# A change to a kernel

A Trainium2 kernel in raw Bass. Each change is traced through the code before it is run; then its result is given, and at the end why.

## The inputs

From the reference program:

~~~python
kernel_name = 'mk_conv_attn_hybrid_d2_conv_nchw768_r4_b6fe8a'
~~~

The reference program's inputs, by name, type and shape:

~~~text
x: float32 [4, 192, 16, 16]
L0_conv_w1: float32 [2, 8, 24, 24]
L0_conv_b1: float32 [2, 8, 24]
L0_conv_w2: float32 [2, 8, 24, 24]
L0_conv_b2: float32 [2, 8, 24]
L1_attn_w_qkv: float32 [192, 576]
L1_attn_b_qkv: float32 [576]
L1_attn_w_proj: float32 [192, 192]
L1_attn_b_proj: float32 [192]
L1_ffn_w_gate: float32 [192, 16]
L1_ffn_expert_bias: float32 [16]
L1_ffn_wg: float32 [16, 192, 384]
L1_ffn_wu: float32 [16, 192, 384]
L1_ffn_wd: float32 [16, 384, 192]
L1_ffn_swg: float32 [192, 384]
L1_ffn_swu: float32 [192, 384]
L1_ffn_swd: float32 [384, 192]
~~~

## The kernel

This version passes the check below. Parts that the changes do not touch are left out, as marked.

~~~python
from contextlib import ExitStack
import numpy as np
import concourse.bass as bass
from concourse import mybir
F32 = mybir.dt.float32
BF16 = mybir.dt.bfloat16
F16 = mybir.dt.float16
F32R = mybir.dt.float32r
I32 = mybir.dt.int32
U32 = mybir.dt.uint32
ALU = mybir.AluOpType
ACT = mybir.ActivationFunctionType
AX = mybir.AxisListType
B, C, H, W = 4, 192, 16, 16
N = H * W
TOK = B * N
NT = TOK // 128
CH = C // 2
WF = W // 2 + 1
MODES = H * WF
MA = 80
# ... lines 22 to 28 left out
HPT = HEADS // 2
SCALE = HD ** -0.5
E, TOPK, FF = 16, 2, 384
FC = FF // 128
TILE = 128
TILES = (TOK * TOPK + E * (TILE - 1)) // TILE
# ... lines 35 to 44 stand in the diff
HALVES = (range(0, NT // 2), range(NT // 2, NT))
NORM_PARTS = (range(0, NT - 2), range(NT - 2, NT))
WQ = 4 * 128 + C
BIAS_SET = 5
MEMBER_STEP = 5 + 2 * NT + 3
def constants():
    h, w = np.meshgrid(np.arange(H), np.arange(W), indexing="ij")
    k1, k2 = np.meshgrid(np.arange(H), np.arange(WF), indexing="ij")
    turn = (np.outer(h.ravel(), k1.ravel()) % H) / H + (np.outer(w.ravel(), k2.ravel()) % W) / W
    angle = 2 * np.pi * turn
    forward = np.concatenate([np.cos(angle), -np.sin(angle)], 1) / np.sqrt(N)
    twice = np.where((k2.ravel() == 0) | (k2.ravel() == W // 2), 1.0, 2.0)[:, None]
    real, imag = twice * np.cos(angle).T / np.sqrt(N), -twice * np.sin(angle).T / np.sqrt(N)
    order = np.arange(N).reshape(N // 4, 4).T.ravel()
    inverse = np.zeros((128, 3, N))
    inverse[:MA, 0], inverse[:MA, 2] = real[:MA, order], imag[:MA, order]
    inverse[:MB, 1], inverse[64:64 + MB, 1] = real[MA:, order], imag[MA:, order]
    p = np.arange(128)
    masks = np.stack([(p // HD == h) | (p == CH + h) for h in range(HPT)], 1) * 1.0
    f = np.concatenate([
        forward.reshape(2, 128, 2 * MODES).transpose(1, 0, 2).reshape(128, -1),
# ... lines 66 to 74 stand in the diff
    g = np.concatenate([before, np.ones((128, 128)), upto[:, :E]], 1)
    return f, g.astype(mybir.dt.np(BF16))
F_FWD = 0
# ... lines 78 to 87 stand in the diff
        def sb(name, shape, dt=F32):
            return ctx.enter_context(nc.sbuf_tensor(name, shape, dt))
# ... lines 90 to 104 stand in the diff
        shared_dn = sb("shared_dn", [128, DN])
        tok = sb("tok", [128, NT, C])
        tok_b = sb("tok_b", [128, NT, C])
        with nc.sbuf_tensor("rounded", [128, E * GU + EXTRA], F32R) as rounded:
            pass
        with nc.sbuf_tensor("before_split", [128, E * GU + EXTRA - SPLIT], F32), nc.sbuf_tensor("split", [128, SPLIT], F32R) as split:
            pass
        main = sb("main", [128, E * GU + EXTRA])
        at = [(E - LATE) * GU]
        def carve(cols, start=None):
            at[0] = (at[0] if start is None else start) + cols
            assert at[0] <= E * GU + EXTRA, at[0]
            return main[:, at[0] - cols:at[0]]
# ... lines 118 to 163 left out
        wproj = carve(3 * C).rearrange("p (j n) -> p j n", j=3)
        bproj = carve(C)
        x2T = carve(B * 2 * N, E * GU).rearrange("p (b k n) -> p b k n", b=B, k=2)
        xhat2 = carve(NT * C).rearrange("p (t c) -> p t c", t=NT)
        assert at[0] <= after_xT
        carve(0, after_xT)
# ... lines 170 to 177 stand in the diff
        temporary = at[0]
        logit = carve(NT * E).rearrange("p (t e) -> p t e", t=NT)
        prob = carve(NT * E).rearrange("p (t e) -> p t e", t=NT)
        small = carve(NT * 4).rearrange("p (s t) -> p s t", s=4)
        top = carve(NT * 8).rearrange("p (t k) -> p t k", t=NT)
        top_i = carve(NT * 8).bitcast(U32).rearrange("p (t k) -> p t k", t=NT)
        top_f = carve(NT * TOPK).rearrange("p (t k) -> p t k", t=NT)
        chosen = carve(NT * TOPK * E).rearrange("p (t k e) -> p t k e", t=NT, k=TOPK)
# ... lines 186 to 191 stand in the diff
        tile_f = carve(NT * TOPK)
        count_i = carve(128).bitcast(I32)
        padded_i = carve(128).bitcast(I32)
        padded = carve(64).bitcast(BF16)
        ended = carve(16).bitcast(BF16)
        is_part = carve(NT * TOPK * 64).bitcast(F16).rearrange("p (s q) -> p s q", s=NT * TOPK)
        is_tile = carve(NT * TOPK * 32).rearrange("p (s q) -> p s q", s=NT * TOPK)
        id_tile = carve(NT * TOPK * 16).bitcast(F16).rearrange("p (s q) -> p s q", s=NT * TOPK)
# ... lines 200 to 202 left out
        y_out = carve(2 * C).rearrange("p (s c) -> p s c", s=2)
        assert at[0] <= after_xT
        hidden = carve(2 * FF, temporary).rearrange("p (s f) -> p s f", s=2)
        assert at[0] <= E * GU + EXTRA - SPLIT
# ... lines 207 to 209 left out
        y_back = carve(NT * TOPK * C, 0).rearrange("p (t k c) -> p t k c", t=NT, k=TOPK)
        out_T = carve(B * 2 * N).rearrange("p (b k n) -> p b k n", b=B, k=2)
        gu_e = lambda e: main[0:CH, bass.ds(e * GU, GU)].rearrange("p (k f) -> p k f", k=2)
        gate_or_up_e = lambda e, m: gu_e(e)[:, :, m * FF:(m + 1) * FF]
        dn_e = lambda e: down_all[:, bass.ds(e * DN, DN)].rearrange("p (k c) -> p k c", k=FC)
        bank = [ctx.enter_context(nc.psum_tensor(f"bank{i}", [128, 512], F32)) for i in range(8)]
        names = """ld_fwd ld_const ld_w1 ld_w2 ld_res ld_attn ld_qkv ld_shared ld_experts ld_late
        zeroed w_zeroed w_split bias_zeroed eps_set negated
        spec_done spec_act spec_dve hid_done hid_ready y_done y_clipped y_ready img_done img_ready
        tok_done tok_ready tok_b_ready stats_ready mv_ready std_ready rstd_ready xhat_ready
        xT_done xT_high xT_low qk_done v_done q_high q_low k_high k_low k_masked_pool k_masked_dve v_ready smax_done smax_ready rT_done qmax_ready
# ... lines 221 to 227 stand in the diff
        S = {n: sem(n) for n in names}
        ld_pix = [sem(f"ld_pix{b}") for b in range(B)]
        gathered = [sem(f"gathered{p}") for p in range(2)]
        y_stored = [sem(f"y_stored{p}") for p in range(2)]
        back = [sem(f"back{i}") for i in range(NT)]
        block = ctx.enter_context(nc.Block())
# ... lines 234 to 240 stand in the diff
            used = engine.value_load(used_i[0:1, 0:1], min_val=SURE, max_val=TILES)
            with engine.Fori(SURE // 2, PAIRS - 1) as i:
# ... lines 243 to 259 stand in the diff
            upto = lambda v: max(0, min(12, -(-12 * (v - 3) // 7)))
            return range(upto(u), upto(u + 1)) if b + 1 < B else range(0)
        def spectrum_units():
            for pair in range(2):
                for b in range(2 * pair, 2 * pair + 2):
                    yield bank[(3 * pair + b % 2) % 4][0:MA, 0:2 * C], y_low[0:MA, b].rearrange("p q r c -> p (q r c)")
                yield bank[(3 * pair + 2) % 4][:, 0:2 * C], y_high[:, 2 * pair:2 * pair + 2, :].rearrange("p b c -> p (b c)")
# ... lines 267 to 278 left out
        def _(sp):
            sp.dma_start(fwd, a["tables_f32"][:, F_FWD:F_INV].rearrange("p (k m) -> p k m", k=2)).then_inc(S["ld_fwd"], 16)
            for b in (1, 3):
                load_pixels(sp, b)
            sp.wait_ge(S["zeroed"], 3)
            load_blocks(sp, w2, a["w2"], S["ld_w2"])
            sp.dma_start(w2[GC:GC + 1, :, :, :], a["b2"].rearrange("r n o -> r (n o)").rearrange("r (q c) -> q r c", c=GC).unsqueeze(0)).then_inc(S["ld_w2"], 16)
            sp.dma_start(inv, a["tables_f32"][:, F_INV:F_IDENT].rearrange("p (k n) -> p k n", k=3)).then_inc(S["ld_const"], 16)
            sp.dma_start(cf[:, :], a["tables_f32"][:, F_IDENT:]).then_inc(S["ld_const"], 16)
            sp.dma_start(cb[:, :], a["tables_bf16"]).then_inc(S["ld_attn"], 16)
            sp.dma_start(x_res, a["x"].rearrange("b c h w -> (b c h w)")
                         .rearrange("(q p f) -> p q f", q=2, p=128)).then_inc(S["ld_res"], 16)
            sp.wait_ge(S["w_zeroed"], 4)
            for m in range(2):
                for k in range(2):
                    sp.dma_start(wqkv_raw[0:CH, k, 256 * m:256 * m + 256].rearrange("p (t n) -> p t n", t=2)[:, :, 0:CH],
                                 a["w_qkv"][k * CH:(k + 1) * CH, m * C:(m + 1) * C].rearrange("p (t n) -> p t n", t=2)).then_inc(S["ld_qkv"], 16)
                sp.dma_start(wqkv_raw[CH:CH + 1, 1, 256 * m:256 * m + 256].rearrange("p (t n) -> p t n", t=2)[:, :, 0:CH],
                             a["b_qkv"][m * C:(m + 1) * C].rearrange("(t n) -> t n", t=2).unsqueeze(0)).then_inc(S["ld_qkv"], 16)
            sp.dma_start(wqkv_raw[0:CH, :, 512:WQ], a["w_qkv"][:, 2 * C:3 * C].rearrange("(k p) n -> p k n", k=2)).then_inc(S["ld_qkv"], 16)
            sp.dma_start(wqkv_raw[CH:CH + 1, 1, 512:WQ], a["b_qkv"][2 * C:3 * C].unsqueeze(0)).then_inc(S["ld_qkv"], 16)
            for r in range(4):
                sp.dma_start(wproj[32 * r:32 * r + HD, :, :],
                             a["w_proj"].rearrange("(j r d) n -> r d j n", r=4, d=HD)[r]).then_inc(S["ld_attn"], 16)
            sp.dma_start(bproj[:, :], a["b_proj"].partition_broadcast(128)).then_inc(S["ld_attn"], 16)
            sp.dma_start(wgate[0:CH, :, :], a["w_gate"].rearrange("(k p) n -> p k n", k=2)).then_inc(S["ld_attn"], 16)
            sp.dma_start(wgate[CH:CH + 1, 1, :], a["expert_bias"].unsqueeze(0)).then_inc(S["ld_attn"], 16)
            sg = shared_gu[0:CH, :].rearrange("p (k f) -> p k f", k=2)
            sp.dma_start(sg[:, :, 0:FF], a["swg"].rearrange("(k p) f -> p k f", k=2)).then_inc(S["ld_shared"], 16)
            sp.dma_start(sg[:, :, FF:], a["swu"].rearrange("(k p) f -> p k f", k=2)).then_inc(S["ld_shared"], 16)
            sp.dma_start(shared_dn[:, :].rearrange("p (k c) -> p k c", k=FC),
                         a["swd"].rearrange("(k p) c -> p k c", k=FC)).then_inc(S["ld_shared"], 16)
            for e in range(E - LATE):
                sp.dma_start(gu_e(e)[:, :, 0:FF], a["wg"][e].rearrange("(k p) f -> p k f", k=2)).then_inc(S["ld_experts"], 16)
# ... lines 313 to 322 stand in the diff
                                         ("pv_done", 3 * B, range(first + 10, E))):
                sp.wait_ge(S[wait], count)
# ... lines 325 to 341 stand in the diff
            sp.wait_ge(S["stored"], 16 * B)
        @block.gpsimd
        def _(pool):
            nc.gpsimd.memset(w1, 0.0).then_inc(S["zeroed"], 1)
            nc.gpsimd.memset(b1, 0.0).then_inc(S["zeroed"], 1)
# ... lines 347 to 351 left out
            nc.gpsimd.memset(wqkv_raw, 0.0).then_inc(S["w_zeroed"], 1)
            nc.gpsimd.memset(wproj, 0.0).then_inc(S["w_zeroed"], 1)
            nc.gpsimd.memset(wgate[:, :, :], 0.0).then_inc(S["w_zeroed"], 1)
            pool.wait_ge(S["w_zeroed"], 3)
            nc.gpsimd.memset(wqkv_raw[CH:CH + 1, 1, 256:512].rearrange("p (t n) -> p t n", t=2)[:, :, CH:CH + HPT], 1.0).then_inc(S["w_zeroed"], 1)
            pool.wait_ge(S["w_zeroed"], 4)
            nc.gpsimd.memset(shared_gu[CH:, :], 0.0).then_inc(S["w_zeroed"], 1)
            pool.wait_ge(S["w_zeroed"], 5)
# ... lines 360 to 365 left out
            nc.gpsimd.tensor_tensor(tok_b[:, :, :], tok[:, :, :],
                                    bproj[:, :].unsqueeze(1).broadcast_to([128, NT, C]), ALU.add).then_inc(S["tok_b_ready"], 1)
# ... lines 368 to 374 left out
            pool.wait_ge(S["k_masked_pool"], 3 * B)
            nc.gpsimd.memset(x2T[CH:, :, :, :], 0.0).then_inc(S["bias_zeroed"], 1)
            pool.wait_ge(S["bias_zeroed"], BIAS_SET + 1)
            nc.gpsimd.memset(x2T[CH:CH + 1, :, 1, :], 1.0).then_inc(S["bias_zeroed"], 1)
            for t in range(NT):
# ... lines 380 to 408 stand in the diff
                load_pixels(act, b)
            act.wait_ge(S["zeroed"], 5)
            load_blocks(act, w1, a["w1"], S["ld_w1"])
            with nc.allow_non_contiguous_dma(reason="a bias per channel"):
                for r in range(2):
                    act.dma_start(b1[IM * r:IM * r + GC, :], a["b1"][r].rearrange("n o -> (n o)").rearrange("(q p) -> p q", p=GC)).then_inc(S["ld_w1"], 16)
            for b in range(B):
                act.wait_ge(S["spec_done"], 2 * b + 1)
                act.activation(spec[:, 0:2, b * MODES:(b + 1) * MODES],
                               bank[2 * b % 4][:, 0:2 * MODES].rearrange("p (q m) -> p q m", q=2), ACT.Copy).then_inc(S["spec_act"], 1)
# ... lines 419 to 426 left out
            def token_major(s):
                pair, h = s // 2, s % 2
                act.wait_ge(S["tok_done"], s + 1)
                dst = tok[:, 4 * pair + h:4 * pair + h + 3:2, :].rearrange("p b (g i) -> p b g i", i=3)
                src = bank[s][:, 0:3 * 128].rearrange("p (i b g) -> p b g i", i=3, b=2)
                act.activation(dst, src, ACT.Copy).then_inc(S["tok_ready"], 1)
            def deviations(tiles, mv, std_sem):
                act.wait_ge(S[mv], tiles.stop)
                act.activation(std[:, tiles.start:tiles.stop], meanvar[:, tiles.start:tiles.stop, 1], ACT.Sqrt, bias=eps_col).then_inc(S[std_sem], 1)
            def xT_high(b):
                act.wait_ge(S["xT_done"], b + 1)
                act.activation(xT[0][0:CH, b, :, :], bank[4 + b][0:CH, :].rearrange("p (k n) -> p k n", k=2), ACT.Copy).then_inc(S["xT_high"], 1)
            def high_parts(b):
# ... lines 440 to 443 left out
                act.activation(k_all[0], bank[1][:, :].rearrange("p (t n) -> p t n", t=2), ACT.Copy).then_inc(S["k_high"], 1)
                if b >= 2:
                    act.wait_ge(S["st_done"], 12 * (b - 1))
                act.activation(q_sb[0][:, b % 2], bank[0][:, :].rearrange("p (t n) -> p t n", t=2), ACT.Copy).then_inc(S["q_high"], 1)
            def values(b):
                if b == 0:
                    act.wait_ge(S["bias_zeroed"], BIAS_SET)
                act.wait_ge(S["v_done"], b + 1)
                if b >= 2:
                    act.wait_ge(S["pv_done"], 3 * (b - 1))
                act.activation(v_sb[:, b % 2, :, :, 0:HD],
# ... lines 455 to 461 stand in the diff
                    act.wait_ge(S["hid_s_ready"], u - 1)
                act.activation(silu_s[u % 2], bank[shared_banks(u)[0]][:, :], ACT.Silu).then_inc(S["silu_s_ready"], 1)
            for s in range(2):
                token_major(s)
            deviations(HALVES[0], "mv_ready", "std_ready")
# ... lines 467 to 497 left out
            for u in range(FC):
                shared_silu(u)
            def columns_high(t, p):
# ... lines 501 to 503 left out
                act.activation(xgT[0][0:CH, p], bank[5][0:CH, 0:256].rearrange("p (k n) -> p k n", k=2), ACT.Copy).then_inc(S["xgT_high"], 1)
            def expert(t):
                return act.value_load(expert_i[0:1, bass.ds(t, 1)], min_val=0, max_val=E - 1)
            def gate_weights_high(t, p, e):
                if not (isinstance(t, int) and t < 2):
                    act.wait_ge(S["gate_done"], t - 1)
                act.activation(w_gate[0][0:CH, p], gate_or_up_e(e, 0), ACT.Copy).then_inc(S["w_gate_high"], 1)
            def up_weights_high(t, e):
                if not (isinstance(t, int) and t < 1):
                    act.wait_ge(S["up_done"], t)
                act.activation(w_up[0][0:CH], gate_or_up_e(e, 1), ACT.Copy).then_inc(S["w_up_high"], 1)
# ... lines 515 to 519 left out
            def hidden_columns(t):
# ... lines 521 to 523 left out
                act.activation(hiddenT, bank[4][:, 0:FF], ACT.Copy).then_inc(S["hT_ready"], 1)
            def step(t, p):
                ahead = not (isinstance(t, int) and t + 2 >= TILES)
# ... lines 527 to 529 left out
                if not (isinstance(t, int) and t + 1 >= TILES):
# ... lines 531 to 537 left out
            act.wait_ge(S["expert_ready"], 1)
# ... lines 539 to 546 left out
            step(0, 0)
            step(1, 1)
            act.wait_ge(S["expert_ready"], 2)
            loop_pairs(act, lambda t, p, half: step(t, p))
            act.activation(ended_act, eps_col, ACT.Copy).then_inc(S["loop_act"], 1)
            for u in range(FC, 2 * FC):
                shared_silu(u)
            for b in range(B):
                act.wait_ge(S["outT_done"], b + 1)
                act.activation(out_T[0:CH, b, :, :], bank[b][0:CH, :].rearrange("p (k n) -> p k n", k=2), ACT.Copy).then_inc(S["outT_ready"], 1)
        @block.vector
        def _(dve):
            vec = nc.vector
            vec.memset(eps_col, EPS).then_inc(S["eps_set"], 1)
            for b in range(B):
# ... lines 562 to 564 left out
                if b == 1:
                    for w, loaded, count in ((w1, "ld_w1", 10), (w2, "ld_w2", 9)):
                        dve.wait_ge(S[loaded], 16 * count)
                        vec.tensor_scalar(w[IM:, :, 0, :], w[IM:, :, 0, :], -1.0, None, ALU.mult).then_inc(S["negated"], 1)
            dve.wait_ge(S["ld_qkv"], 8 * 16)
            for cols, scale in ((slice(0, 256), SCALE), (slice(256, WQ), 1.0)):
                vec.tensor_scalar(wqkv[0][:, :, cols], wqkv_raw[:, :, cols], scale, None, ALU.mult).then_inc(S["w_split"], 1)
            dve.wait_ge(S["w_split"], 2)
            for cols, scale in ((slice(0, 256), SCALE), (slice(256, WQ), 1.0)):
                vec.scalar_tensor_tensor(wqkv[1][:, :, cols], wqkv_raw[:, :, cols], scale, wqkv[0][:, :, cols].bitcast(F32),
                                         ALU.mult, ALU.subtract).then_inc(S["w_split"], 1)
            for u, (v, dst) in enumerate(spectrum_units()):
                dve.wait_ge(S["y_done"], u + 1)
                c = clipped[0:v.shape[0], u % 2]
# ... lines 579 to 582 left out
            def add_input(z):
                pair, jj = z // 2, z % 2
                dve.wait_ge(S["img_done"], z + 1)
                vec.tensor_tensor(img[:, pair, 384 * jj:384 * jj + 384], bank[4 + z][:, 0:384],
                                  x_res[:, pair, 384 * jj:384 * jj + 384], ALU.add).then_inc(S["img_ready"], 1)
            def statistics(tiles, sem_stats, sem_mv, ready):
                for t in tiles:
                    ready(t)
                    vec.bn_stats(stats[:, t, :], tok[:, t, :]).then_inc(S[sem_stats], 1)
                for t in tiles:
                    dve.wait_ge(S[sem_stats], t + 1)
                    vec.bn_aggr(meanvar[:, t, :], stats[:, t, :]).then_inc(S[sem_mv], 1)
            def normal(tiles, dst, part, sem_std, sem_rstd, sem_out):
                dve.wait_ge(S[sem_std], part + 1)
                vec.reciprocal(rstd[:, tiles.start:tiles.stop], std[:, tiles.start:tiles.stop]).then_inc(S[sem_rstd], 1)
                dve.wait_ge(S[sem_rstd], part + 1)
                for t in tiles:
                    vec.tensor_scalar(dst[:, t, :], tok[:, t, :], meanvar[:, t, 0:1], rstd[:, t:t + 1],
                                      ALU.subtract, ALU.mult).then_inc(S[sem_out], 1)
# ... lines 602 to 629 left out
            def normalise(quad):
# ... lines 631 to 638 left out
                vec.tensor_tensor(o_sb[:, b % 2, j], bank[6 + s][:, 0:N], den[:, s], ALU.mult).then_inc(S["norm_ready"], 1)
            def add_attention(b):
# ... lines 641 to 643 left out
                vec.tensor_tensor(tok[:, 2 * b:2 * b + 2, :], tok_b[:, 2 * b:2 * b + 2, :],
                                  bank[5][:, 0:2 * C].rearrange("p (h c) -> p h c", h=2), ALU.add).then_inc(S["attn_ready"], 1)
            for z in range(3):
                add_input(z)
            for half in range(2):
                statistics(HALVES[half], "stats_ready", "mv_ready", lambda t: dve.wait_ge(S["tok_ready"], 2 * (t // 4) + t % 2 + 1))
                normal(HALVES[half], xhat, half, "std_ready", "rstd_ready", "xhat_ready")
                if half == 0:
# ... lines 652 to 658 left out
            for b in range(B):
# ... lines 660 to 664 left out
                for u in range(12):
# ... lines 666 to 670 left out
                    if u == 11 and b == B - 1:
                        normal(NORM_PARTS[0], xhat2, 0, "std2", "rstd2", "xhat2_ready")
# ... lines 673 to 677 left out
            normal(NORM_PARTS[1], xhat2, 1, "std2", "rstd2", "xhat2_ready")
            def shared_hidden(u):
                dve.wait_ge(S["silu_s_ready"], u + 1)
                dve.wait_ge(S["su_done"], u + 1)
                if u == FC:
                    dve.wait_ge(S["shared_done"], 2)
                vec.tensor_tensor(hid_s[:, u % FC, :], silu_s[u % 2], bank[shared_banks(u)[1]][:, :], ALU.mult).then_inc(S["hid_s_ready"], 1)
            def shared_rows(u):
                dve.wait_ge(S["shared_done"], u + 1)
                vec.tensor_tensor(tok_b[:, 2 * u:2 * u + 2, :], tok[:, 2 * u:2 * u + 2, :],
                                  bank[7 - u % 2][:, 0:2 * C].rearrange("p (h c) -> p h c", h=2), ALU.add).then_inc(S["shared_ready"], 1)
            steps = [0]
            def step(instruction):
# ... lines 691 to 693 left out
            def per_tile(x, n=E):
                return x.unsqueeze(2).broadcast_to([128, NT, n])
# ... lines 696 to 700 left out
            step(vec.tensor_reduce(small[:, 0, :], lg, AX.X, ALU.max))
            step(vec.tensor_tensor(logit, lg, per_tile(small[:, 0, :]), ALU.subtract))
            dve.wait_ge(S["exp_logit_ready"], 1)
            step(vec.reduce_sum(small[:, 1, :], prob, AX.X))
            step(vec.reciprocal(small[:, 2, :], small[:, 1, :]))
            step(vec.tensor_tensor(prob, prob, per_tile(small[:, 2, :]), ALU.mult))
# ... lines 707 to 711 left out
            dve.wait_ge(S["route"], steps[0])
            step(vec.tensor_copy(top_f, top_i[:, :, 0:TOPK]))
            step(vec.tensor_tensor(chosen, iota[:, 0:E].unsqueeze(1).unsqueeze(1).broadcast_to([128, NT, TOPK, E]),
                                   top_f.unsqueeze(3).broadcast_to([128, NT, TOPK, E]), ALU.is_equal))
            step(vec.tensor_tensor(member, chosen[:, :, 0, :], chosen[:, :, 1, :], ALU.add))
            assert steps[0] == MEMBER_STEP
# ... lines 718 to 728 stand in the diff
            step(vec.reduce_sum(slot_f.rearrange("p (t k) -> p t k", t=NT), at_slot, AX.X))
            step(vec.tensor_copy(slot_i, slot_f))
            step(vec.tensor_scalar(part_i, slot_i, TILE - 1, None, ALU.bitwise_and))
            step(vec.tensor_scalar(tile_i, slot_i, 7, None, ALU.logical_shift_right))
            step(vec.tensor_copy(part_f, part_i))
            step(vec.tensor_copy(tile_f, tile_i))
            dve.wait_ge(S["end_done"], 1)
            vec.tensor_tensor(ended[0:E, :], bank[4][0:E, 384:416], tile_start, ALU.is_le).then_inc(S["ended_ready"], 1)
            pairs = NT * TOPK
            vec.tensor_tensor(is_tile, iota[:, 0:32].unsqueeze(1).broadcast_to([128, pairs, 32]),
                              tile_f.unsqueeze(2).broadcast_to([128, pairs, 32]), ALU.is_equal).then_inc(S["is_tile_ready"], 1)
            vec.tensor_tensor(is_part, iota.unsqueeze(1).broadcast_to([128, pairs, 128]),
# ... lines 741 to 749 stand in the diff
            dve.wait_ge(S["used_ready"], 2)
            vec.tensor_copy(used_i[0:1, 0:1], tile_used[0:1, 0:1]).then_inc(S["expert_ready"], 1)
            def hidden_rows(t, p):
                dve.wait_ge(S["silu_ready"], t + 1)
                dve.wait_ge(S["up_done"], t + 1)
                if not (isinstance(t, int) and t < 2):
                    dve.wait_ge(S["hT_done"], t - 1)
                vec.tensor_tensor(hidden[:, p, :], silu[:, p, :], bank[2 + p][:, 0:FF], ALU.mult).then_inc(S["hidden_ready"], 1)
            def down_rows(t, p, half):
                dve.wait_ge(S["down_done"], t + 1)
                if not (isinstance(t, int) and t < 2):
                    dve.wait_ge(y_stored[p], 16 * half)
                vec.tensor_copy(y_out[:, p, :], bank[6][:, 0:C]).then_inc(S["y_out_ready"], 1)
            def expert(t):
                return dve.value_load(expert_i[0:1, bass.ds(t, 1)], min_val=0, max_val=E - 1)
# ... lines 765 to 774 left out
            def expert_step(t, p, half):
                ahead = not (isinstance(t, int) and t + 2 >= TILES)
# ... lines 777 to 780 left out
                if not (isinstance(t, int) and t + 1 >= TILES):
# ... lines 782 to 784 left out
                down_rows(t, p, half)
            dve.wait_ge(S["expert_ready"], 1)
# ... lines 787 to 796 left out
            hidden_rows(0, 0)
            up_weights_low(1, e1)
            expert_step(0, 0, 0)
            expert_step(1, 1, 0)
            dve.wait_ge(S["expert_ready"], 2)
# ... lines 802 to 808 stand in the diff
            for u in range(FC, 2 * FC):
                shared_hidden(u)
            dve.wait_ge(S["shared_ready"], 2)
            for t in range(NT // 2):
                mix(t)
# ... lines 814 to 819 left out
        def _(pe):
            mm, tr = nc.tensor.matmul, nc.tensor.transpose
# ... lines 822 to 848 left out
            for u, (dst, _) in enumerate(spectrum_units()):
                pair, k = u // 3, u % 3
                pe.wait_ge(S["hid_ready"], GROUPS * (pair + 1))
                if u >= 4:
                    pe.wait_ge(S["y_ready"], u - 3)
                for q in range(GROUPS):
                    if k < 2:
                        m = (2 * pair + k) * MODES
                        last = mm(dst[:, 2 * q * GC:2 * (q + 1) * GC], hid[:, q, m:m + MA], w2[:, q, :, :], start=True, stop=True)
                    else:
                        for bb in range(2):
                            m = (2 * pair + bb) * MODES + MA
# ... lines 861 to 865 left out
            def inverse(z):
                pair, jj = z // 2, z % 2
                pe.wait_ge(S["y_ready"], 3 * (pair + 1))
                if z == 0:
                    pe.wait_ge(S["hid_ready"], 8)
                for j in range(2):
                    for k in range(3):
                        for bb in range(2):
                            b, rows = 2 * pair + bb, slice(0, 128 if k == 1 else MA)
                            y = y_high[:, b, :] if k == 1 else y_low[0:MA, b, :, k // 2, :]
                            last = mm(bank[4 + z][64 * bb:64 * bb + 64, j * C:(j + 1) * C], inv[rows, k, (2 * jj + j) * 64:(2 * jj + j) * 64 + 64],
                                      y, start=(k == 0), stop=(k == 2))
                last.then_inc(S["img_done"], 1)
            def token_major(s):
                pair, h = s // 2, s % 2
                pe.wait_ge(S["img_ready"], 2 * (pair + 1))
                if s == 0:
                    pe.wait_ge(S["y_ready"], 6)
                for i in range(3):
                    last = tr(bank[s][:, 128 * i:128 * i + 128], img[:, pair, 256 * i + 128 * h:256 * i + 128 * h + 128], ident)
                last.then_inc(S["tok_done"], 1)
            def xhat_T(b):
# ... lines 888 to 890 left out
                for k in range(2):
                    for h in range(2):
                        last = tr(bank[4 + b][0:CH, 256 * k + 128 * h:256 * k + 128 * h + 128], xhat[:, 2 * b + h, k * CH:(k + 1) * CH], ident)
# ... lines 894 to 942 left out
            def maxima_rows(b):
# ... lines 944 to 950 left out
                for t in range(2):
                    for qh in range(2):
                        last = tr(bank[5][0:CH + HPT, t * N + 128 * qh:t * N + 128 * qh + 128], negmax[:, t, qh, :], ident)
# ... lines 954 to 1024 left out
            def shared_gate_up(u):
                half, f = u // FC, u % FC
                for m in range(2):
                    for b in range(2):
                        for k in range(2):
                            last = mm(bank[shared_banks(u)[m]][:, b * N:(b + 1) * N],
                                      shared_gu[:, k * 2 * FF + m * FF + 128 * f:k * 2 * FF + m * FF + 128 * f + 128],
                                      x2T[:, 2 * half + b, k, :], start=(k == 0), stop=(k == 1))
                    last.then_inc(S["su_done" if m else "sg_done"], 1)
            def shared_down(u):
                for h in range(2):
                    t = 2 * u + h
                    for f in range(FC):
                        last = mm(bank[7 - u % 2][:, h * C:(h + 1) * C], hid_s[:, f, 128 * (t % 4):128 * (t % 4) + 128],
                                  shared_dn[:, f * C:(f + 1) * C], start=(f == 0), stop=(f == FC - 1))
                last.then_inc(S["shared_done"], 1)
            def rank_and_count():
# ... lines 1042 to 1047 left out
                for t in range(NT - 1):
                    mm(rank[:, t + 1:, :], ones, member[:, t:t + 1, :].broadcast_to([128, NT - 1 - t, E]),
                       start=False, stop=False, skip_group_check=True)
            def base():
                pe.wait_ge(S["padded_ready"], 1)
                rank = bank[5][:, 0:NT * E].rearrange("p (t e) -> p t e", t=NT)
                mm(rank, padded[0:E, :], before[0:E, 0:E].unsqueeze(1).broadcast_to([E, NT, E]), start=False, stop=True,
                   skip_group_check=True).then_inc(S["base_done"], 1)
                mm(bank[4][0:E, 384:416], upto, padded[0:E, 0:32], start=True, stop=True).then_inc(S["end_done"], 1)
            def slot_tokens():
                pe.wait_ge(S["ended_ready"], 1)
                mm(bank[4][0:1, 448:480], ones[0:E, 0:1], ended[0:E, :], start=True, stop=True)
                pe.wait_ge(S["is_part_ready"], 1)
                pe.wait_ge(S["id_tile_ready"], 1)
                for s in range(NT * TOPK):
                    last = mm(bank[5][:, 128:160], is_part[:, s, :], id_tile[:, s, :], start=(s == 0), stop=(s == NT * TOPK - 1))
                last.then_inc(S["inv_done"], 1)
# ... lines 1065 to 1074 stand in the diff
                    for k in range(2):
                        last = mm(bank[4][:, t * E:(t + 1) * E], x2T[:, t // 2, k, 128 * (t % 2):128 * (t % 2) + 128],
                                  wgate[:, k, :], start=(k == 0), stop=(k == 1))
                last.then_inc(S["logits_done"], 1)
            pe.wait_ge(S["w_zeroed"], 5)
            pe.wait_ge(S["ld_shared"], 3 * 16)
            pe.wait_ge(S["ld_attn"], 8 * 16)
            attend(3 * B - 1)
# ... lines 1083 to 1092 stand in the diff
            gate_logits(NORM_PARTS[1])
            shared_gate_up(1)
            pe.wait_ge(S["attn_ready"], B)
            rank_and_count()
            pe.wait_ge(S["norm_ready"], 12)
            base()
            shared_gate_up(2)
            slot_tokens()
            pe.wait_ge(S["hid_s_ready"], FC)
            shared_down(0)
# ... lines 1103 to 1109 stand in the diff
                    pe.wait_ge(S["xgT_low"], t)
                for k in range(2):
                    last = tr(bank[5][0:CH, 128 * k:128 * k + 128], xg[:, p, k * CH:(k + 1) * CH], ident)
                last.then_inc(S["xg_done"], 1)
            def gate_up(t, p, m):
# ... lines 1115 to 1123 left out
            def hidden_T(t, p):
# ... lines 1125 to 1127 left out
                for f in range(FC):
                    last = tr(bank[4][:, 128 * f:128 * f + 128], hidden[:, p, 128 * f:128 * f + 128], ident)
                last.then_inc(S["hT_done"], 1)
            def down(t, e):
# ... lines 1132 to 1134 left out
                else:
                    pe.wait_ge(S["y_out_ready"], t)
                for f in range(FC):
                    last = mm(bank[6][:, 0:C], hiddenT[:, 128 * f:128 * f + 128], down_all[:, bass.ds(e * DN + f * C, C)],
                              start=(f == 0), stop=(f == FC - 1))
                last.then_inc(S["down_done"], 1)
            def expert(t):
                return pe.value_load(expert_i[0:1, bass.ds(t, 1)], min_val=0, max_val=E - 1)
            def step(t, p, half):
                more = not (isinstance(t, int) and t + 1 >= TILES)
# ... lines 1145 to 1147 left out
                if not (isinstance(t, int) and t + 2 >= TILES):
                    tokens_T(t + 2, p, half + 1)
# ... lines 1150 to 1157 left out
            step(0, 0, 0)
            step(1, 1, 0)
            pe.wait_ge(S["expert_ready"], 2)
            loop_pairs(pe, step)
            pe.wait_ge(S["loop_act"], 1)
            pe.wait_ge(S["loop_dve"], 1)
            for u in range(FC, 2 * FC):
                shared_gate_up(u)
            pe.wait_ge(S["hid_s_ready"], 2 * FC)
            shared_down(2)
            shared_down(3)
            for b in range(B):
                pe.wait_ge(S["mixed"], 2 * b + 2)
                for k in range(2):
                    for h in range(2):
                        last = tr(bank[b][0:CH, 256 * k + 128 * h:256 * k + 128 * h + 128], tok_b[:, 2 * b + h, k * CH:(k + 1) * CH], ident)
# ... lines 1174 to 1178 left out
def kernel(**inputs):
# ... lines 1180 to 1183 left out
    arrays = {k: np.ascontiguousarray(inputs[v]) for k, v in _NAMES.items()}
    arrays.update(tables_f32=tables[0], tables_bf16=tables[1])
    aps = {k: nc.dram_tensor(k, v.shape, mybir.dt.from_np(v.dtype), kind="ExternalInput").ap() for k, v in arrays.items()}
    out = nc.dram_tensor("out", [B, C, H, W], F32, kind="ExternalOutput").ap()
    program(nc, aps, out)
    return run_bass_kernel_spmd(nc, [arrays], core_ids=[0]).results[0]["out"]
~~~

## The check

Each version is built for the chip and then run in the instruction-level simulator with its race detector on. The run must end, and the outputs must be finite and agree with the reference within bounds. A version can fail by a data race, a semaphore race, a deadlock, NaN or inf, wrong values, a read of memory that it has not written, or a refusal by the build. The simulator fills memory that was never written with NaN and refuses most reads of bytes that still belong to an earlier tile.

## Change 1, to the kernel above

~~~diff
--- before.py
+++ after.py
@@ -35,10 +35,9 @@
 SURE = TOK * TOPK // TILE
 PAIRS = (TILES - 1) // 2
 assert SURE % 2 == 0 and TILES % 2 == 1
-SLOTS = TILES * TILE
 GU = 2 * 2 * FF
 DN = FC * C
-EXTRA = 13200
+EXTRA = 13240
 SPLIT = 2 * 2 * 2 * TILE + 3 * 2 * 2 * FF
 LATE = 14
 EPS = 1e-5
@@ -66,9 +65,10 @@
         inverse.reshape(128, -1),
         np.eye(128),
         np.tile(np.arange(128), (128, 1)),
-        p[:, None] + 128 * np.repeat(np.arange(NT), TOPK)[None, :],
+        TOPK * (p[:, None] + 128 * np.repeat(np.arange(NT), TOPK)[None, :]) + np.arange(NT * TOPK)[None, :] % TOPK + 1,
         masks,
         np.tile(128 * np.arange(32), (128, 1)),
+        TOK * TOPK + 1 + p[:, None],
     ], 1).astype(np.float32)
     before = (p[:, None] < p[None, :]) * 1.0
     upto = (p[:, None] <= p[None, :]) * 1.0
@@ -78,10 +78,11 @@
 F_INV = F_FWD + 2 * 2 * MODES
 F_IDENT = F_INV + 3 * N
 F_IOTA = F_IDENT + 128
-F_TOKEN = F_IOTA + 128
-F_MASK = F_TOKEN + NT * TOPK
+F_PAIR = F_IOTA + 128
+F_MASK = F_PAIR + NT * TOPK
 F_TILE0 = F_MASK + HPT
-F_ALL = F_TILE0 + 32
+F_SPARE = F_TILE0 + 32
+F_ALL = F_SPARE + 1
 def program(nc, a, out):
     ctx = ExitStack()
     with ctx:
@@ -90,15 +91,16 @@
         def sem(name):
             return ctx.enter_context(nc.semaphore(name))
         xhat_rows = nc.dram_tensor("xhat_rows", [TOK, C], F32).ap()
-        slot_rows = nc.dram_tensor("slot_rows", [SLOTS, C], F32).ap()
+        pair_rows = nc.dram_tensor("pair_rows", [TOK * TOPK + TILE, C], F32).ap()
         cf = sb("cf", [128, F_ALL - F_IDENT])
         cb = sb("cb", [128, 256 + E], BF16)
         table = lambda start, end: cf[:, start - F_IDENT:end - F_IDENT]
         ident = table(F_IDENT, F_IOTA)
-        iota = table(F_IOTA, F_TOKEN)
-        token_id = table(F_TOKEN, F_MASK)
+        iota = table(F_IOTA, F_PAIR)
+        pair_id = table(F_PAIR, F_MASK)
         mask = table(F_MASK, F_TILE0)
-        tile_start = table(F_TILE0, F_ALL)[0:E, :]
+        tile_start = table(F_TILE0, F_SPARE)[0:E, :]
+        spare_row = table(F_SPARE, F_ALL)
         before, ones, upto = cb[:, 0:128], cb[:, 128:256], cb[0:E, 256:256 + E]
         down_all = sb("down_all", [128, E * DN])
         shared_gu = sb("shared_gu", [128, GU])
@@ -170,8 +172,8 @@
         hid_s = carve(FC * 512).rearrange("p (f n) -> p f n", f=FC)
         silu_s = [carve(512) for _ in range(2)]
         weight = carve(NT * TOPK).rearrange("p (t k) -> p t k", t=NT)
-        slot_i = carve(NT * TOPK).bitcast(I32)
-        slot_token = carve(32).bitcast(U32)
+        slot_token = carve(32).bitcast(I32)
+        slot_pair = carve(32).bitcast(U32)
         expert_i = carve(32).bitcast(I32)
         used_i = carve(2).bitcast(I32)
         tile_used = carve(32)
@@ -186,6 +188,9 @@
         member = carve(NT * E // 2).bitcast(BF16).rearrange("p (t e) -> p t e", t=NT)
         at_slot = carve(NT * TOPK * E).rearrange("p (t k e) -> p t k e", t=NT, k=TOPK)
         slot_f = carve(NT * TOPK)
+        slot_i = carve(NT * TOPK).bitcast(I32)
+        pair_i = carve(32).bitcast(I32)
+        spare = carve(32)
         part_i = carve(NT * TOPK).bitcast(I32)
         tile_i = carve(NT * TOPK).bitcast(I32)
         part_f = carve(NT * TOPK)
@@ -221,7 +226,7 @@
         st_done exp_ready pv_done recip_ready den_ready norm_ready proj_done attn_ready
         stats2 mv2 std2 rstd2 xhat2_ready xhat2_stored x2T_done x2T_ready
         logits_done exp_logit_ready route rank_done count_done base_done end_done inv_done
-        padded_ready ended_ready is_part_ready is_tile_ready id_tile_ready expert_ready used_ready loop_act loop_dve rows_zeroed slot_token_ready
+        padded_ready ended_ready is_part_ready is_tile_ready id_tile_ready expert_ready used_ready loop_act loop_dve pair_ready slot_pair_ready slot_token_ready
         sg_done su_done silu_s_ready hid_s_ready shared_done shared_ready
         xg_done xgT_high xgT_low w_gate_high w_gate_low w_up_high w_up_low gate_done up_done silu_ready hidden_ready hT_done hT_ready down_done y_out_ready
         mixed half_mixed outT_done outT_ready stored""".split()
@@ -234,7 +239,7 @@
         def one_head_keys(engine, b, part, t):
             return engine.tensor_tensor(k_sb[part][:, b % 2, t], k_all[part][:, t, :].bitcast(F32).unsqueeze(1).broadcast_to([128, HPT, N]),
                                         mask.unsqueeze(2).broadcast_to([128, HPT, N]), ALU.mult)
-        def loop_pairs(engine, step, skipped=None):
+        def loop_pairs(engine, step):
             with engine.Fori(1, SURE // 2) as i:
                 step(2 * i, 0, i)
                 step(2 * i + 1, 1, i)
@@ -243,17 +248,13 @@
                 with engine.If(used > 2 * i):
                     step(2 * i, 0, i)
                     step(2 * i + 1, 1, i)
-                if skipped:
-                    with engine.Else():
-                        skipped(False)
             with engine.If(used > 2 * (PAIRS - 1)):
                 for t in range(2 * (PAIRS - 1), TILES):
                     step(t, t % 2, t // 2)
-            if skipped:
-                with engine.Else():
-                    skipped(True)
         def shared_banks(u):
-            return ((0, 2), (1, 3), (6, 7))[u % FC]
+            return ((1, 3), (0, 2), (6, 7))[u % FC]
+        def x2T_bank(b):
+            return bank[b == 1]
         def max_bank(n):
             return bank[2 + n % 3 if n < 12 else n % 2][:, :]
         def max_units(b, u):
@@ -313,10 +314,6 @@
                 sp.dma_start(gu_e(e)[:, :, FF:], a["wu"][e].rearrange("(k p) f -> p k f", k=2)).then_inc(S["ld_experts"], 16)
             for e in range(E):
                 sp.dma_start(dn_e(e), a["wd"][e].rearrange("(k p) c -> p k c", k=FC)).then_inc(S["ld_experts"], 16)
-            sp.wait_ge(S["w_zeroed"], 5)
-            for t in range(SURE, TILES, 2):
-                rows = slot_rows[t * TILE:min(t + 2, TILES) * TILE, :].rearrange("(p r) c -> p (r c)", p=128 - CH)
-                sp.dma_start(rows, shared_gu[CH:, 0:rows.shape[1]]).then_inc(S["rows_zeroed"], 16)
             first = E - LATE
             keys = [first + 2 + 4 * part + 2 * slot + e for slot in range(2) for part in range(2) for e in range(2)]
             for wait, count, experts in (("st_done", 12 * (B - 1), keys[:4]), ("st_done", 12 * B, keys[4:] + [first, first + 1]),
@@ -325,17 +322,11 @@
                 for e in experts:
                     sp.dma_start(gu_e(e)[:, :, 0:FF], a["wg"][e].rearrange("(k p) f -> p k f", k=2)).then_inc(S["ld_late"], 16)
                     sp.dma_start(gu_e(e)[:, :, FF:], a["wu"][e].rearrange("(k p) f -> p k f", k=2)).then_inc(S["ld_late"], 16)
-            def store(t, p):
-                sp.wait_ge(S["y_out_ready"], t + 1)
-                sp.dma_start(slot_rows[bass.ds(t * TILE, TILE), :], y_out[:, p, :]).then_inc(y_stored[p], 16)
-            def skipped(last):
-                sp.sem_inc(y_stored[0], 32 if last else 16)
-                sp.sem_inc(y_stored[1], 16)
-            sp.wait_ge(S["rows_zeroed"], 16 * -(-(TILES - SURE) // 2))
-            store(0, 0)
-            store(1, 1)
-            sp.wait_ge(S["expert_ready"], 2)
-            loop_pairs(sp, lambda t, p, half: store(t, p), skipped)
+            sp.wait_ge(y_stored[0], 16 * ((TILES + 1) // 2))
+            sp.wait_ge(y_stored[1], 16 * (TILES // 2))
+            for t in range(NT):
+                sp.dma_start(y_back[:, t].rearrange("p k c -> p (k c)"),
+                             pair_rows[TOPK * TILE * t:TOPK * TILE * (t + 1), :].rearrange("(p k) c -> p (k c)", k=TOPK)).then_inc(back[t], 16)
             for b in range(B):
                 sp.wait_ge(S["outT_ready"], b + 1)
                 sp.dma_start(out[b].rearrange("(k p) h w -> p k (h w)", k=2), out_T[0:CH, b]).then_inc(S["stored"], 16)
@@ -380,29 +371,53 @@
                 pool.wait_ge(S["xhat2_ready"], t + 1)
                 pool.dma_start(xhat_rows[128 * t:128 * t + 128, :], xhat2[:, t, :]).then_inc(S["xhat2_stored"], 16)
             pool.wait_ge(S["is_tile_ready"], 1)
-            nc.gpsimd.tensor_tensor(id_tile, is_tile, token_id.unsqueeze(2).broadcast_to([128, NT * TOPK, 32]), ALU.mult).then_inc(S["id_tile_ready"], 1)
+            nc.gpsimd.tensor_tensor(id_tile, is_tile, pair_id.unsqueeze(2).broadcast_to([128, NT * TOPK, 32]), ALU.mult).then_inc(S["id_tile_ready"], 1)
             pool.wait_ge(S["xhat2_stored"], 16 * NT)
             pool.wait_ge(S["slot_token_ready"], 1)
             def gather(t):
                 if t >= 2:
                     pool.wait_ge(S["xg_done"], t - 1)
                 pool.indirect_dma_start(xg[:, t % 2, :], None, xhat_rows,
-                                        bass.IndirectOffsetOnAxis(ap=slot_token[:, t:t + 1], axis=0)).then_inc(gathered[t % 2], 16)
-            for t in range(SURE + 2):
+                                        bass.IndirectOffsetOnAxis(ap=slot_token[:, t:t + 1].bitcast(U32), axis=0)).then_inc(gathered[t % 2], 16)
+            def scatter(t):
+                pool.wait_ge(S["y_out_ready"], t + 1)
+                pool.indirect_dma_start(pair_rows, bass.IndirectOffsetOnAxis(ap=slot_pair[:, t:t + 1], axis=0),
+                                        y_out[:, t % 2, :], None).then_inc(y_stored[t % 2], 16)
+            for t in range(4):
                 gather(t)
+            pool.wait_ge(S["slot_pair_ready"], 1)
+            for t in range(0, SURE - 2, 2):
+                for tt in (t, t + 1):
+                    gather(tt + 4)
+                    scatter(tt)
             pool.wait_ge(S["expert_ready"], 2)
             used = pool.value_load(used_i[0:1, 0:1], min_val=SURE, max_val=TILES)
-            for t in range(SURE + 2, TILES, 2):
-                with pool.If(used > t - 2):
-                    for tt in range(t, min(t + 2, TILES)):
-                        gather(tt)
-            pool.wait_ge(y_stored[0], 16 * ((TILES + 1) // 2))
-            pool.wait_ge(y_stored[1], 16 * (TILES // 2))
-            for t in range(NT):
-                for k in range(TOPK):
-                    j = t * TOPK + k
-                    pool.indirect_dma_start(y_back[:, t, k, :], None, slot_rows,
-                                            bass.IndirectOffsetOnAxis(ap=slot_i[:, j:j + 1].bitcast(U32), axis=0)).then_inc(back[t], 16)
+            for t in range(SURE - 2, 2 * PAIRS, 2):
+                pair = (t, t + 1) if t < 2 * (PAIRS - 1) else (t, t + 1, t + 2)
+                if pair[-1] + 1 < TILES:
+                    with pool.If(used > t + 2):
+                        for tt in pair:
+                            if tt + 4 < TILES:
+                                gather(tt + 4)
+                            scatter(tt)
+                    with pool.Else():
+                        if t < SURE:
+                            for tt in pair:
+                                scatter(tt)
+                        else:
+                            with pool.If(used > t):
+                                for tt in pair:
+                                    scatter(tt)
+                            with pool.Else():
+                                for p in range(2):
+                                    pool.sem_inc(y_stored[p], 16)
+                else:
+                    with pool.If(used > t):
+                        for tt in pair:
+                            scatter(tt)
+                    with pool.Else():
+                        pool.sem_inc(y_stored[0], 32)
+                        pool.sem_inc(y_stored[1], 16)
         @block.scalar
         def _(act):
             for b in (0, 2):
@@ -455,7 +470,7 @@
                                bank[5][:, 0:2 * C].rearrange("p (k h d) -> p k h d", k=2, d=HD), ACT.Copy).then_inc(S["v_ready"], 1)
             def tokens_for_experts(b):
                 act.wait_ge(S["x2T_done"], b + 1)
-                act.activation(x2T[0:CH, b, :, :], bank[b % 2][0:CH, :].rearrange("p (k n) -> p k n", k=2), ACT.Copy).then_inc(S["x2T_ready"], 1)
+                act.activation(x2T[0:CH, b, :, :], x2T_bank(b)[0:CH, :].rearrange("p (k n) -> p k n", k=2), ACT.Copy).then_inc(S["x2T_ready"], 1)
             def shared_silu(u):
                 act.wait_ge(S["sg_done"], u + 1)
                 if u >= 2:
@@ -718,11 +733,11 @@
             step(vec.reduce_sum(small[:, 1, :], top[:, :, 0:TOPK], AX.X))
             step(vec.reciprocal(small[:, 2, :], small[:, 1, :]))
             put(vec.tensor_tensor(weight, top[:, :, 0:TOPK], per_tile(small[:, 2, :], TOPK), ALU.mult))
+            shared_hidden(0)
             dve.wait_ge(S["count_done"], 1)
             step(vec.tensor_scalar(count_i[0:E, :], bank[4][0:E, 256:384], float(TILE - 1), None, ALU.add))
             step(vec.tensor_scalar(padded_i[0:E, :], count_i[0:E, :], -TILE, None, ALU.bitwise_and))
             vec.tensor_copy(padded[0:E, :], padded_i[0:E, :]).then_inc(S["padded_ready"], 1)
-            shared_hidden(0)
             dve.wait_ge(S["base_done"], 1)
             step(vec.tensor_tensor(at_slot, chosen, bank[5][:, 0:NT * E].rearrange("p (t e) -> p t e", t=NT)
                                    .unsqueeze(2).broadcast_to([128, NT, TOPK, E]), ALU.mult))
@@ -741,9 +756,15 @@
                               part_f.unsqueeze(2).broadcast_to([128, pairs, 128]), ALU.is_equal).then_inc(S["is_part_ready"], 1)
             shared_hidden(1)
             dve.wait_ge(S["inv_done"], 1)
-            vec.tensor_copy(slot_token, bank[5][:, 128:160]).then_inc(S["slot_token_ready"], 1)
+            numbers = bank[5][:, 128:160]
+            vec.tensor_scalar(pair_i, numbers, 1.0, -1.0, ALU.max, ALU.add).then_inc(S["pair_ready"], 1)
+            dve.wait_ge(S["pair_ready"], 1)
+            vec.tensor_scalar(slot_token, pair_i, 1, None, ALU.logical_shift_right).then_inc(S["slot_token_ready"], 1)
             vec.tensor_scalar(expert_i[0:1, :], bank[4][0:1, 448:480], float(E - 1), None, ALU.min).then_inc(S["expert_ready"], 1)
             shared_hidden(2)
+            vec.tensor_scalar(spare, numbers, 0.0, spare_row, ALU.is_equal, ALU.mult).then_inc(S["pair_ready"], 1)
+            dve.wait_ge(S["pair_ready"], 2)
+            vec.scalar_tensor_tensor(slot_pair, numbers, -1.0, spare, ALU.add, ALU.add).then_inc(S["slot_pair_ready"], 1)
             vec.tensor_scalar(tile_used[0:1, 0:32], bank[4][0:1, 448:480], float(E), None, ALU.is_lt).then_inc(S["used_ready"], 1)
             dve.wait_ge(S["used_ready"], 1)
             vec.reduce_sum(tile_used[0:1, 0:1], tile_used[0:1, 0:32], AX.X).then_inc(S["used_ready"], 1)
@@ -802,7 +823,7 @@
             loop_pairs(dve, expert_step)
             vec.memset(ended_dve, 0.0).then_inc(S["loop_dve"], 1)
             def mix(t):
-                dve.wait_ge(back[t], 16 * TOPK)
+                dve.wait_ge(back[t], 16)
                 vec.scalar_tensor_tensor(tok[:, t, :], y_back[:, t, 0, :], weight[:, t, 0:1], tok_b[:, t, :], ALU.mult, ALU.add).then_inc(S["half_mixed"], 1)
                 dve.wait_ge(S["half_mixed"], t + 1)
                 vec.scalar_tensor_tensor(tok_b[:, t, :], y_back[:, t, 1, :], weight[:, t, 1:2], tok[:, t, :], ALU.mult, ALU.add).then_inc(S["mixed"], 1)
@@ -1065,10 +1086,10 @@
             def tokens_for_experts(b):
                 pe.wait_ge(S["xhat2_ready"], 2 * b + 2)
                 if b >= 2:
-                    pe.wait_ge(S["x2T_ready"], b - 1)
+                    pe.wait_ge(S["x2T_ready"], 1 if b == 2 else 3)
                 for k in range(2):
                     for h in range(2):
-                        last = tr(bank[b % 2][0:CH, 256 * k + 128 * h:256 * k + 128 * h + 128], xhat2[:, 2 * b + h, k * CH:(k + 1) * CH], ident)
+                        last = tr(x2T_bank(b)[0:CH, 256 * k + 128 * h:256 * k + 128 * h + 128], xhat2[:, 2 * b + h, k * CH:(k + 1) * CH], ident)
                 last.then_inc(S["x2T_done"], 1)
             def gate_logits(tiles):
                 for t in tiles:
@@ -1083,10 +1104,11 @@
             for b in range(B - 1):
                 tokens_for_experts(b)
             pe.wait_ge(S["exp_ready"], 48)
-            pe.wait_ge(S["x2T_ready"], B - 1)
+            pe.wait_ge(S["x2T_ready"], 2)
             pe.wait_ge(S["bias_zeroed"], BIAS_SET + 2)
             shared_gate_up(0)
             project_out(B - 1)
+            pe.wait_ge(S["x2T_ready"], B - 1)
             gate_logits(NORM_PARTS[0])
             tokens_for_experts(B - 1)
             pe.wait_ge(S["x2T_ready"], B)
@@ -1103,7 +1125,7 @@
             pe.wait_ge(S["ld_experts"], 16 * (2 * (E - LATE) + E))
             pe.wait_ge(S["ld_late"], 16 * 2 * LATE)
             pe.wait_ge(S["expert_ready"], 1)
-            pe.wait_ge(S["slot_token_ready"], 1)
+            pe.wait_ge(S["slot_pair_ready"], 1)
             def tokens_T(t, p, half):
                 pe.wait_ge(gathered[p], 16 * half + 16)
                 if not (isinstance(t, int) and t < 1):
~~~

### Trace

1. Hunks in order.
   - `EXTRA` 13200 to 13240; `SLOTS` goes.
   - `pair_id` replaces `token_id`, and `spare_row` is a new column of `cf`.
   - DRAM `pair_rows` of 2048+128 rows replaces `slot_rows`.
   - `slot_pair` is carved. `slot_i`, `pair_i` and `spare` are temporaries.
   - Semaphores: `pair_ready` and `slot_pair_ready` in, `rows_zeroed` out.
   - `loop_pairs` loses `skipped`. `shared_banks` order changes; `x2T_bank` is new.
   - SP loses the zero rows and stores, and gains linear `y_back` loads.
   - GpSimd gains `scatter`, reordered gathers and nested `If`.
   - VectorE moves `shared_hidden(0)` and forms `pair_i`, `slot_token`, `spare`, `slot_pair`.
   - `mix` waits 16. PE waits change for `x2T_ready` and `slot_pair_ready`.

2. Constants. TOK=1024, NT=8, TILES=4080//128=31, SURE=16, PAIRS=15.

3. Space. `main` is (24576+13240)*4=151264 bytes. `down_all` 36864, `shared_gu` 6144, `shared_dn` 2304 and `tok`+`tok_b` 12288 bring it to 208864. `cf` is 311 columns, 1244 bytes, and `cb` 544, giving 210652. The Trainium skill's SBUF page gives about 208 KiB usable. The visible sum leaves about 2,200 bytes, and growth is 164. Any tensor in left-out lines cannot be added.

4. Carves. Columns kept after `after_xT` total 1536+1024+16+32+32+32+2+32=2706. Temporaries reach 1104 at the end of `spare`, and 3296 in all. `hidden` ends at `after_xT`+3474 and must be at most 7608 past `E*GU`; it grew 16 against 40 of room.

5. Could `spare`, written after `expert_ready` reaches 1, lie under an operand of the split region? If `after_xT` is above 3798 it falls near that region's start. `xgT` there is written only after `xg_done`, and PE now does `pe.wait_ge(S["slot_pair_ready"], 1)` before `tokens_T`. A `w_gate` placed there would not be covered. The carving lines are left out, so no fault is shown.

6. Numbers. `pair_id` for token 1023, k=1 is 2*1023+1+1=2048, exact in F16. One slot receives one pair, so the matmul yields pair+1, or 0 when empty. `pair_i`=max(n,1)-1, and `slot_token` is that shifted by 1: pair 2047 gives token 1023, an empty slot gives 0. `slot_pair` = n-1+spare: full 2047, empty p=127: -1+2049+127=2175, the last row of 2176. All indices are in bounds, and those of `slot_pair` are distinct within one tile.

7. Operands. `scalar_tensor_tensor(slot_pair, numbers, -1.0, spare, ...)` has one PSUM and one SBUF tensor input, within the one-PSUM-input rule. `spare_row` is `[128,1]` fp32. `pair_ready` reaches 1 before `pair_i` is read and 2 before `spare` is read. `cf` was already read by VectorE as `iota`. Closed.

8. Banks. `bank[b == 1]` gives banks 0,1,0,0. b=2 waits `x2T_ready` 1 and b=3 waits 3, matching bank 0's previous users. `shared_gate_up(0)` writes banks 1 and 3 after `x2T_ready` 2 and `exp_ready` 48, and reads x2T of b=0,1. Unit 1 writes 0 and 2 after `x2T_ready` 4. `gate_logits(NORM_PARTS[0])` now has its own wait for 3. Bank 5 is not overwritten by `tokens_T` until `slot_pair_ready`.

9. VectorE move. `shared_hidden(0)` needs `su_done` 1 and `silu_s_ready` 1. PE issues `shared_gate_up(0)` before `rank_and_count`, so neither depends on `padded_ready`. No cycle.

10. Gathers. Initially 0..3; gather 3 waits `xg_done` 2, from the second preloop transpose, whose call is left out. Loop t=0..12 gathers 4..17 and scatters 0..13. t=14: with used>16 it gathers 18,19; otherwise it scatters only. t=26: with used>28 it gathers 30. t=28 scatters 28,29,30 or adds 32 and 16. Executed pair T consumes T+2,T+3, issued under used>T one block earlier. Gather tt+4 waits for `tokens_T(tt+2)` of step tt, which needs only already issued gathers and scatters through tt-1. No cycle.

11. Semaphore counts. Even tiles number 16, so `y_stored[0]` is 256; odd number 15, so 240. Skipped pairs add the same. `down_rows` at t=2 waits `y_stored[0]` 16. Scatter t+2 follows that wait, so two scatters do not overlap on one parity.

12. Readback. SP waits both totals, then row 2*(128t+p)+k lands at `y_back[p,t,k]`. Every pair row was scattered; `mix` waits 16 for one DMA. The removed zero rows are no longer read.

13. Are scatters of opposite parity ordered? `scatter(0)` waits `y_out_ready` 1 and `scatter(1)` waits 2. `down_rows(1)` waits on no `y_stored`. For t=5, VectorE waits `y_stored[1]` 32, meaning scatters 1 and 3; scatter 4 is on `y_stored[0]`. `gather(tt + 4)` waits only `xg_done`. So scatter 5 may be issued while scatter 4 is in flight.

14. Do they overlap? `spare_row` depends on p alone, not t. If tiles 4 and 5 both have slot 127 empty, both write `pair_rows` row 2175. Each expert's count is rounded up to 128, so 2048 pairs over 16 experts give partial last tiles, and neighbouring one-tile experts are both empty at high p. Unused trailing tiles up to the pair boundary are also wholly empty. The Trainium skill's DMA page says two DMAs through the same engine or queue are not ordered in their writes; a completion wait is required. None exists. The data is never read, since SP reads rows 0..2047, so values survive, but two unordered writes reach the same DRAM bytes.

15. Weighing. Arithmetic, banks, counts and control flow close. The split-region question rests on unseen carves. The one fault visible is the unordered write pair on the spare rows of `pair_rows`, expected with ordinary routing. Whether the detector reports overlap of data-dependent DRAM rows is the remaining doubt. The forecast is a data race, with moderate confidence.

Verdict before the run: it fails with a data race (chance of passing: 45 in 100).

### Result

The version failed with a data race.

~~~text
RaceCondition: Single-core race (core 0)
WRITE(pair_rows) without proper synchronization with prior op WRITE(pair_rows) that updates y_stored0 to 16, but this WRITE only waited on y_stored0 >= 0. Both are SDMA packets (numbered per (queue, engine) ring, over the whole run, in the order their producers registered them): prior is packet #13 on SWDGE queue 0 (qPoolDynamic) engine 8; current is packet #15 on SWDGE queue 0 (qPoolDynamic) engine 8: same ring (engine 8), but no packet from #13 up to (not including) #15 carries DMB or WB, and a bit on the later packet itself orders nothing before it. Remedy: DMB or WB on the earlier packet ( [cut]
Prior Instruction I-261 :  PL DMACopy out=[dt.float32@pair_rows_set:[[192, 2176], [1, 192]]] in=[dt.float32@main_set+28160:[[37816, 128], [1, 192]], dt.uint32@main_set+31280:[[37816, 128], [1, 1]], R[Pool_last_index_259]] queue=qPoolDynamic mode=Copy oob_is_err=True cce_op=AluOpType.bypass single_packet=False ant_dge_precooked=False  update:S[y_stored0]+=16
Current Instruction I-269 :  PL DMACopy out=[dt.float32@pair_rows_set:[[192, 2176], [1, 192]]] in=[dt.float32@main_set+28352:[[37816, 128], [1, 192]], dt.uint32@main_set+31281:[[37816, 128], [1, 1]], R[Pool_last_index_267]] queue=qPoolDynamic mode=Copy oob_is_err=True cce_op=AluOpType.bypass single_packet=False ant_dge_precooked=False  update:S[y_stored1]+=16
~~~

## Trying a fix

Steps 13 and 14 found this: prior I-261 is `scatter(0)` (`y_stored0` to 16), current I-269 is `scatter(1)`, both writing `pair_rows`. The current write waited on `y_stored0 >= 0`. The message is cut after its remedy. Each scatter needs its predecessor's completion, including across parities.

~~~diff
--- before.py
+++ after.py
@@ -381,4 +381,6 @@
                                         bass.IndirectOffsetOnAxis(ap=slot_token[:, t:t + 1].bitcast(U32), axis=0)).then_inc(gathered[t % 2], 16)
             def scatter(t):
+                if t >= 1:
+                    pool.wait_ge(y_stored[(t - 1) % 2], 16 * ((t + 1) // 2))
                 pool.wait_ge(S["y_out_ready"], t + 1)
                 pool.indirect_dma_start(pair_rows, bass.IndirectOffsetOnAxis(ap=slot_pair[:, t:t + 1], axis=0),
~~~

The wait count is 16 for t=1 and t=2, 32 for t=3 and 240 for t=30, exactly the predecessor's total. A tile runs only when all earlier ones ran, so no skipped increment is counted. The predecessor is already issued and its DMA completes alone, so no cycle arises. The next increment of the awaited semaphore follows in GpSimd order. A hidden fault in the readback or tail branches remains possible. Chance of passing: 86 in 100.

The patched version stopped with an error in the simulator.

~~~text
RuntimeError: Attempt to update semaphore #218 y_stored0 but it's being used by a software dma
~~~

### A second try, on top of the first

The run reached a new stop: `y_stored0` receives an update while "being used by a software dma". The message no longer names the `pair_rows` race, which points to a second fault hidden behind it. The change made GpSimd indirect DMAs in `scatter` the producers of `y_stored`, yet kept the compensation for skipped pairs: `pool.sem_inc(y_stored[p], 16)` and, for the final block, `pool.sem_inc(y_stored[0], 32)` and `pool.sem_inc(y_stored[1], 16)`. No other printed instruction updates `y_stored` outside `scatter`. A repair has to leave both semaphores to their DMAs and still tell SP that every executed scatter has landed. The scatters are now chained, so awaiting the last executed one suffices. That tile is known in the branches without a following pair. A separate semaphore, raised once by GpSimd, then replaces SP's fixed totals.

~~~diff
--- before.py
+++ after.py
@@ -227,5 +227,5 @@
         stats2 mv2 std2 rstd2 xhat2_ready xhat2_stored x2T_done x2T_ready
         logits_done exp_logit_ready route rank_done count_done base_done end_done inv_done
-        padded_ready ended_ready is_part_ready is_tile_ready id_tile_ready expert_ready used_ready loop_act loop_dve pair_ready slot_pair_ready slot_token_ready
+        padded_ready ended_ready is_part_ready is_tile_ready id_tile_ready expert_ready used_ready loop_act loop_dve pair_ready slot_pair_ready slot_token_ready scattered
         sg_done su_done silu_s_ready hid_s_ready shared_done shared_ready
         xg_done xgT_high xgT_low w_gate_high w_gate_low w_up_high w_up_low gate_done up_done silu_ready hidden_ready hT_done hT_ready down_done y_out_ready
@@ -323,6 +323,5 @@
                     sp.dma_start(gu_e(e)[:, :, 0:FF], a["wg"][e].rearrange("(k p) f -> p k f", k=2)).then_inc(S["ld_late"], 16)
                     sp.dma_start(gu_e(e)[:, :, FF:], a["wu"][e].rearrange("(k p) f -> p k f", k=2)).then_inc(S["ld_late"], 16)
-            sp.wait_ge(y_stored[0], 16 * ((TILES + 1) // 2))
-            sp.wait_ge(y_stored[1], 16 * (TILES // 2))
+            sp.wait_ge(S["scattered"], 1)
             for t in range(NT):
                 sp.dma_start(y_back[:, t].rearrange("p k c -> p (k c)"),
@@ -386,4 +385,8 @@
                 pool.indirect_dma_start(pair_rows, bass.IndirectOffsetOnAxis(ap=slot_pair[:, t:t + 1], axis=0),
                                         y_out[:, t % 2, :], None).then_inc(y_stored[t % 2], 16)
+            def scatter_last(tiles):
+                for tt in tiles:
+                    scatter(tt)
+                pool.wait_ge(y_stored[tiles[-1] % 2], 16 * (tiles[-1] // 2 + 1))
             for t in range(4):
                 gather(t)
@@ -405,20 +408,12 @@
                     with pool.Else():
                         if t < SURE:
-                            for tt in pair:
-                                scatter(tt)
+                            scatter_last(pair)
                         else:
                             with pool.If(used > t):
-                                for tt in pair:
-                                    scatter(tt)
-                            with pool.Else():
-                                for p in range(2):
-                                    pool.sem_inc(y_stored[p], 16)
+                                scatter_last(pair)
                 else:
                     with pool.If(used > t):
-                        for tt in pair:
-                            scatter(tt)
-                    with pool.Else():
-                        pool.sem_inc(y_stored[0], 32)
-                        pool.sem_inc(y_stored[1], 16)
+                        scatter_last(pair)
+            pool.sem_inc(S["scattered"], 1)
         @block.scalar
         def _(act):
~~~

No engine instruction updates `y_stored` now. Exactly one branch runs the last tile group: its wait is 128 on `y_stored[1]` after tile 15, or 256 on `y_stored[0]` after tile 30. Earlier scatters are ordered before it by the chain, so `scattered` covers them all. VectorE's waits concern executed tiles only. The risks are one more semaphore, the detector's handling of a bare increment after a wait, and a further hidden fault in the readback. Chance of passing: 84 in 100.

The patched version passed the check.

The passing run confirms the chain and the separate completion signal together; neither was passed alone, and the patched version was not run on a chip. The patch cures both faults and gives up the overlap between scatters of opposite parity. The last forecast's "128 on `y_stored[1]` after tile 15, or 256 on `y_stored[0]` after tile 30" is incomplete: an intermediate end, such as tile 27, waits for 224 on `y_stored[1]`.

## Why change 1 failed

Two writes on one ring are not ordered by their place in it. The message states the rule, and `scatter(1)` had no wait on the completion of `scatter(0)`. The message does not say whether the checker compared actual rows or the whole access pattern. The earlier kernel stored to fixed, disjoint slices of `slot_rows`, so its stores needed no order among themselves.

The second rule is the second message's: the simulator refuses an update such as `sem_inc` of a semaphore that a software DMA is using. The Trainium skill's DMA page likewise asks for a dedicated semaphore for DMA. Before the change, `y_stored` belonged to stores issued from SP, and SP's `sem_inc` for skipped pairs passed the check. The change moved the stores to GpSimd's software queue and kept such increments there. `scattered`, raised by GpSimd alone, replaces them.

The chip is not harmed by the first pair, by the code: real rows 0 to 2047 are each written once, and SP never reads the spare rows 2048 to 2175. Not run on a chip.

The trace in hindsight. The forecast was right. Steps 13 and 14 decided it, and what they say of the missing wait and the shared spare rows holds. Their example was tiles 4 and 5, while the checker stopped at 0 and 1. Step 14's claim that neighbouring tiles are empty at high p is a guess about routing.

Step 11 balanced the totals but did not ask whether GpSimd may add to a semaphore that its own software DMAs update. The first fault hid that one, and step 15 named only one.

Steps 3 and 5 rested on left-out lines. The build reached the simulator, so space closes. Step 5's condition holds: column 31280 less 2608 puts `after_xT` at 28672, or 4096 past `E*GU`, above 3798. So `spare` does reach into the split region. The patched version leaves that carve alone, and no race was reported there.

To carry over. When stores to fixed slices become indirect scatters into one DRAM tensor, check whether two scatters that can be in flight together may write the same rows, as padding entries that share rows do. If they may, the later one must wait for the completion of the earlier one, across buffer parities too. When such stores move to the software queue, leave their semaphores to the DMAs and signal skipped work through another one.
